# A change to a kernel

A Trainium2 kernel in raw Bass. Each change is traced through the code before it is run; then its result is given, and at the end why.

## The inputs

The reference program's inputs, by name, type and shape:

~~~text
x: float32 [16, 256, 256]
ctx_1024: float32 [16, 256, 256]
L0_attn_w_attn: float32 [768, 256]
L0_attn_w_proj: float32 [256, 256]
L0_xattn_W_diff: float32 [256, 256]
L0_xattn_b_diff: float32 [256]
L0_xattn_ln_g: float32 [256]
L0_xattn_ln_b: float32 [256]
L0_xattn_W1: float32 [1024, 256]
L0_xattn_b1: float32 [1024]
L0_xattn_W2: float32 [256, 1024]
L0_xattn_b2: float32 [256]
L0_ffn_w_router: float32 [256]
L0_ffn_W_qkv: float32 [768, 256]
L0_ffn_W_out: float32 [256, 256]
L0_ffn_g1: float32 [256]
L0_ffn_g2: float32 [256]
L0_ffn_W1: float32 [682, 256]
L0_ffn_W2: float32 [682, 256]
L0_ffn_W3: float32 [256, 682]
~~~

## The kernel

This version passes the check below. Parts that the changes do not touch are left out, as marked.

~~~python
from contextlib import ExitStack
import numpy as np
import concourse.bass as bass
from concourse import mybir
F32 = mybir.dt.float32
F32R = mybir.dt.float32r
BF16 = mybir.dt.bfloat16
ALU = mybir.AluOpType
ACT = mybir.ActivationFunctionType
AX = mybir.AxisListType
B, T, D = 16, 256, 256
P = 128
TT = T // P
DC = D // P
NH, HD = 16, 16
# ... lines 16 to 20 left out
LN_EPS, RMS_EPS, DEN_EPS, PROB_EPS = 1e-5, 1e-6, 1e-6, 1e-8
NEG = -3.0e38
NRAW = 3
ROW = D * TT
CONST = {}
# ... lines 26 to 49 stand in the diff
FIRST = STEPS[0][0]
WEIGHTS_AT = {(0, FIRST): 3} | {(0, f"a_scput_{g}"): 1 for g in range(1, 8)} | {(1, FIRST): 1, (1, "b_pnorm"): 1,
              (1, "b_sid"): 1}
# ... lines 53 to 55 left out
        self.sem, self.per_row = sem, per_row
    def __call__(self, b, k=None):
        return self.sem, b * self.per_row + (self.per_row if k is None else k)
def first(b):
    return isinstance(b, int) and b == 0
def rounds(eng, steps, weights=None):
    def one(i, outside=True):
        for name, skew in STEPS:
            if weights and outside and (i, name) in WEIGHTS_AT:
                weights(WEIGHTS_AT[i, name])
            if name in steps and not (outside and not 0 <= i - skew < B):
                steps[name](i - skew)
    for i in range(FILL):
        one(i)
    with eng.bass.Fori(FILL, B, engines=(eng.engine,), hint_back_edge=True) as i:
# ... lines 71 to 77 stand in the diff
            return ctx.enter_context(nc.sbuf_tensor(name, shape, dt))
        def sig(name, per_row=1):
            return Signal(ctx.enter_context(nc.semaphore(name)), per_row)
        const = sb("const", [P, NCONST])
        C = {n: const[:, s] for n, s in CONST.items()}
        tri, neg_mask = C["tri_ones"][:, 0:P], C["neg_mask"]
# ... lines 84 to 95 left out
        def pair(name, shape):
            return sb(name + "_hi", shape, F32R), sb(name + "_lo", shape, F32R)
        wa = pair("w_attn", [P, DC, 3 * D])
        wp = pair("w_proj", [P, DC, D])
        wd = sb("w_diff", [P, DC, D])
# ... lines 101 to 105 left out
        w3 = pair("w_ffn_3", [P, FFP // P, D])
        wcqk = sb("w_ffn_qk", [P, DC, 2 * D])
        xin = sb("x_in", [P, TT, D])
        a_norm = sb("a_norm", [P, TT, D])
        a_tr = pair("a_tr", [P, DC, T])
# ... lines 111 to 121 stand in the diff
        x1 = sb("x1", [P, TT, D])
# ... lines 123 to 129 stand in the diff
        b_f1 = sb("b_f1", [P, TT, D])
        b_s0 = pair("b_s0", [P, 512])
        b_s1 = pair("b_s1", [P, 512])
        b_s2 = pair("b_s2", [P, 512])
# ... lines 134 to 154 left out
        before = sb("before", [P, 3 * T], BF16)
# ... lines 156 to 173 left out
        c_r1 = sb("c_rms1", [P, TT])
# ... lines 175 to 181 left out
        bank = [ctx.enter_context(nc.psum_tensor(f"bank{n}", [P, 512], F32)) for n in range(8)]
        a0, a1, a2, b0, b1, c0, c1, c2 = bank
# ... lines 184 to 193 left out
        ]
        LOADS_A, LOADS_B = 3, 4
        FOLD = {LOADS_A + k: k for k in range(DC)}
# ... lines 197 to 218 stand in the diff
        b_pairtp, b_pairput, b_sid, b_sexp = sig("b_pairtp", 2), sig("b_pairput", 2), sig("b_sid"), sig("b_sexp")
        b_fd, b_zinv, b_fput = sig("b_fd", TT), sig("b_zinv", TT), sig("b_fput", TT)
        b_fmean, b_frstd, b_fnormed, b_fb2, b_htp, b_hhi, b_hlo = (
            sig("b_fmean", 2 * TT), sig("b_frstd", 2), sig("b_fnormed", TT), sig("b_fb2"), sig("b_htp"),
            sig("b_hhi"), sig("b_hlo"))
        b_up, b_gelu, b_ghi, b_glo, b_down = sig("b_up", 4), sig("b_gelu", 8), sig("b_ghi", 4), sig("b_glo", 4), sig("b_down", 4)
        b_o, b_omean, b_orstd, b_onormed, b_done = (
            sig("b_o"), sig("b_omean", 2 * TT), sig("b_orstd", 2), sig("b_onormed", TT), sig("b_done", TT))
        c_mean, c_rstd, c_normed, c_rms1 = sig("c_mean", 2 * TT), sig("c_rstd", 2), sig("c_normed", TT), sig("c_rms1", 4)
        c_rscore, c_sbc, c_before, c_rank, c_rkput, c_sels, c_selu, c_nsel, c_ob = (
            sig("c_rscore", TT), sig("c_sbc"), sig("c_before", 4), sig("c_rank"), sig("c_rkput"), sig("c_sels", TT),
            sig("c_selu", TT + 1), sig("c_nsel"), sig("c_ob", TT))
        c_ht, c_hput, c_qk, c_v, c_qkput, c_vput = (
            sig("c_ht"), sig("c_hput"), sig("c_qk"), sig("c_v"), sig("c_qkput", 3), sig("c_vput", 2))
        c_score, c_max, c_exp, c_etp, c_etput, c_att = (
            sig("c_score", 2), sig("c_max", 4), sig("c_exp", 16), sig("c_etp", 4), sig("c_etput", 4), sig("c_att"))
        c_o, c_xo, c_h2put, c_h2rms, c_h2tp, c_h2hi, c_h2lo = (
            sig("c_o", 2), sig("c_xo"), sig("c_h2put", 2), sig("c_h2rms", 4), sig("c_h2tp"), sig("c_h2hi"), sig("c_h2lo"))
        c_gu, c_tanh, c_gate, c_gtp, c_gthi, c_gtlo, c_ff, c_y, c_scat, c_done = (
            sig("c_gu", 3), sig("c_tanh", 2), sig("c_gate", 4), sig("c_gtp", 2), sig("c_gthi", 2), sig("c_gtlo", 2),
            sig("c_ff"), sig("c_y"), sig("c_scat"), sig("c_done"))
# ... lines 240 to 246 stand in the diff
        def flat(a):
            return a.rearrange("p a b -> p (a b)")
        def heads(a):
            return a.rearrange("p (h q) -> p h q", h=4)
# ... lines 251 to 255 left out
        def _(sp):
            sp.dma_start(const[:, :], consts).then_inc(const_in.sem, 16)
            sp.dma_start(xin[:, :, :], x_rows[0]).then_inc(x_in.sem, 16)
# ... lines 259 to 264 stand in the diff
            sp.dma_start(wcv[:, :, :], w_cv).then_inc(w_plain.sem, 16)
            sp.dma_start(wo[:, :, :], w_out).then_inc(w_plain.sem, 16)
            sp.dma_start(wd[:, :, :], w_diff).then_inc(wd_in.sem, 16)
            def next_x(b):
                sp.wait_ge(*a_normed(b))
                sp.sem_inc(passed.sem, 1)
                sp.wait_ge(*a_kept(b))
                sp.sem_inc(passed.sem, 1)
# ... lines 273 to 281 stand in the diff
                sp.dma_start(out_rows[b], ob[:, :, :]).then_inc(out_done.sem, 16)
# ... lines 283 to 297 stand in the diff
        @block.gpsimd
        def _(pool):
            nc.gpsimd.memset(ones_bf[:, :], 1.0).then_inc(ones_set.sem, 1)
# ... lines 301 to 303 left out
            def power(b, source, in_, eps, out_, done):
                pool.wait_ge(*source(b))
                pool.sem_inc(passed.sem, 1)
                nc.gpsimd.tensor_scalar(out_, in_, eps, None, ALU.add).then_inc(done.sem, 1)
                pool.wait_ge(*done(b, 1))
                nc.gpsimd.tensor_tensor(out_, out_, C["minus_half"][:, 0:out_.shape[1]], ALU.pow).then_inc(done.sem, 1)
            def a_rstd_(b):
                power(b, a_mean, a_mv[:, :, 1], LN_EPS, a_rs[:, :], a_rstd)
            def a_kept_(b):
                if not first(b):
                    pool.wait_ge(*b_kept(b - 1))
                    pool.wait_ge(*b_normed(b - 1))
# ... lines 316 to 336 stand in the diff
            def b_rstd_(b):
                power(b, b_mean, b_mv[:, :, 1], LN_EPS, b_rs[:, :], b_rstd)
            def b_kept_(b):
                pool.wait_ge(*a_done(b))
                if not first(b):
                    pool.wait_ge(*c_ob(b - 1))
                else:
                    pool.wait_ge(vec_in.sem, 48)
                add_bc(x2[:, :, :], x1[:, :, :], ln_b_bc).then_inc(b_kept.sem, 1)
            def b_qb_(b):
                pool.wait_ge(*b_normed(b))
                if not first(b):
                    pool.wait_ge(*b_o(b - 1))
                add_bc(qb[:, :, :], qc[:, 0:TT, :], b_diff_bc).then_inc(b_qb.sem, 1)
# ... lines 351 to 366 left out
            def c_rms1_(b):
# ... lines 368 to 374 left out
                pool.wait_ge(*c_rms1(b, 3))
                if not first(b):
                    pool.wait_ge(*c_sels(b - 1))
                nc.gpsimd.tensor_tensor(c_r1[:, :], c_ms[:, :], C["minus_half"], ALU.pow).then_inc(c_rms1.sem, 1)
            def c_h2rms_(b):
                pool.wait_ge(*c_h2put(b))
                pool.sem_inc(passed.sem, 1)
                nc.gpsimd.tensor_scalar(c_r2[:, :], c_sq2[:, :], RMS_EPS, None, ALU.add).then_inc(c_h2rms.sem, 1)
                pool.wait_ge(*c_h2rms(b, 1))
                nc.gpsimd.tensor_tensor(c_r2[:, :], c_r2[:, :], C["minus_half"][:, 0:1], ALU.pow).then_inc(c_h2rms.sem, 1)
                pool.wait_ge(*c_h2rms(b, 2))
                pool.sem_inc(passed.sem, 1)
                nc.gpsimd.tensor_scalar(c_r2h[:, :], c_r2[:, :], 0.5, None, ALU.mult).then_inc(c_h2rms.sem, 1)
# ... lines 388 to 394 stand in the diff
            def copy(out_, in_, done, scale=1.0):
                act_in(out_, in_, ACT.Copy, scale=scale).then_inc(done.sem, 1)
            upcoming = iter(range(len(loads)))
# ... lines 398 to 412 left out
            def a_thi_(b):
# ... lines 414 to 417 left out
            def a_qout_(b):
                act_e.wait_ge(*a_qk(b, 1))
                act_in(a_e0[:, :], a1[:, :], ACT.Exp).then_inc(a_qout.sem, 1)
                act_in(flat(qT[:, :, :]), a1[:, :], ACT.Relu).then_inc(a_qout.sem, 1)
            def a_kout_(b):
                act_e.wait_ge(*a_qk(b))
                act_in(a_e1[:, :], a2[:, :], ACT.Exp).then_inc(a_kout.sem, 1)
                act_in(flat(kT[:, :, :]), a2[:, :], ACT.Relu).then_inc(a_kout.sem, 1)
            def a_vput_(b):
                act_e.wait_ge(*a_val(b))
                for m in range(2):
                    for t in range(TT):
                        copy(parity(vM[m][:, t, :], m), parity(a0[:, t * D:(t + 1) * D], m), a_vput)
# ... lines 431 to 459 stand in the diff
            def tanh_sums(s, done):
                for n in range(s, s + TT):
                    act_in(prob[:, n, :], qc[:, n, :], ACT.Tanh, accum_out=b_sum[:, n:n + 1]).then_inc(done.sem, 1)
            def b_tanhk_(b):
                act_e.wait_ge(*ctx_in_s(b))
# ... lines 465 to 468 left out
            def b_tanhq_(b):
                act_e.wait_ge(*b_normed(b))
# ... lines 471 to 474 left out
            def b_log_(b):
# ... lines 476 to 490 left out
            def gelu(j):
                def step(b):
                    act_e.wait_ge(*b_up(b, j + 1))
                    if j >= 2:
                        act_e.wait_ge(*b_glo(b, j - 1))
                    for n in range(2):
                        f = 2 * j + n
                        act_in(prob[:, 2 * (j % 2) + n, :], b0[:, n * T:(n + 1) * T], ACT.Gelu,
                               bias=b1p[:, f:f + 1]).then_inc(b_gelu.sem, 1)
                return step
            def gelu_hi(j):
                def step(b):
                    act_e.wait_ge(*b_gelu(b, 2 * j + 2))
                    if j >= 2:
                        act_e.wait_ge(*b_down(b, j - 1))
                    copy((b_s2, b_s1)[j % 2][0][:, :], flat(prob[:, 2 * (j % 2):2 * (j % 2) + 2, :]), b_ghi)
# ... lines 507 to 519 left out
            def c_exp_(g):
                def step(b):
                    act_e.wait_ge(*c_max(b, g + 1))
                    if g >= 2:
                        act_e.wait_ge(*c_etp(b, g - 1))
                    for j in range(4):
                        n = 4 * g + j
                        act_in(c_e[g % 2][:, j * R:(j + 1) * R], (c1, c2)[g % 2][:, j * R:(j + 1) * R], ACT.Exp,
                               bias=c_nmax[:, n:n + 1]).then_inc(c_exp.sem, 1)
                return step
            def c_etput_(g):
                def step(b):
                    act_e.wait_ge(*c_etp(b, g + 1))
                    copy(c_et[g], c0[:, :], c_etput)
# ... lines 534 to 539 left out
            def c_h2hi_(b):
                act_e.wait_ge(*c_h2tp(b))
                copy(flat(c_hs[0][:, :, :]), c0[:, 0:D], c_h2hi)
            def c_tanh_(j):
                def step(b):
                    gate_bank, _, _, n = GATE[j]
                    act_e.wait_ge(*c_gu(b, j + 1))
                    if j == 0:
                        act_e.wait_ge(*c_h2rms(b, 3))
                    act_in(c_e[j][:, 0:n], gate_bank[:, 0:n], ACT.Tanh, scale=c_r2h[:, 0:1]).then_inc(c_tanh.sem, 1)
                return step
            def c_gthi_(j):
                def step(b):
                    act_e.wait_ge(*c_gtp(b, j + 1))
# ... lines 554 to 560 stand in the diff
                   | {f"c_tanh_{j}": c_tanh_(j) for j in range(2)} | {f"c_gthi_{j}": c_gthi_(j) for j in range(2)},
                   split_weights)
        @block.vector
        def _(dve):
            ts, tt, stt = nc.vector.tensor_scalar, nc.vector.tensor_tensor, nc.vector.scalar_tensor_tensor
            upcoming = iter(range(len(loads)))
            def split_weights(count):
                for _ in range(count):
# ... lines 569 to 571 left out
                    if loads[n][3:]:
                        stt(loads[n][2][1], full, loads[n][3], high, ALU.mult, ALU.subtract).then_inc(raw_lo.sem, 1)
                    else:
                        tt(loads[n][2][1], full, high, ALU.subtract).then_inc(raw_lo.sem, 1)
            def low(out_, full, high, done):
                tt(out_, full, high.bitcast(F32), ALU.subtract).then_inc(done.sem, 1)
# ... lines 578 to 589 left out
            def a_mean_(b):
# ... lines 591 to 594 left out
            def a_normed_(b):
# ... lines 596 to 599 left out
            def a_tlo_(b):
                dve.wait_ge(*a_thi(b))
                low(flat(a_tr[1][:, :, :]), a0[:, :], flat(a_tr[0][:, :, :]), a_tlo)
            def phi(out_, e, done):
                stt(out_, e, 1.0, out_, ALU.min, ALU.add).then_inc(done.sem, 1)
            def a_phi_q_(b):
                dve.wait_ge(*a_qout(b))
                phi(flat(qT[:, :, :]), a_e0[:, :], a_phi)
            def a_phi_k_(b):
                dve.wait_ge(*a_kout(b))
                phi(flat(kT[:, :, :]), a_e1[:, :], a_phi)
            def a_sput_(b):
# ... lines 612 to 638 stand in the diff
                dve.wait_ge(*a_kept(b))
                tt(flat(x1[:, :, :]), flat(x1[:, :, :]), a1[:, :], ALU.add).then_inc(a_done.sem, 1)
            def b_mean_(b):
                dve.wait_ge(*a_done(b))
                if first(b):
                    dve.wait_ge(vec_in.sem, 48)
                    dve.wait_ge(b1_fold.sem, DC)
                    tt(b1p[:, :], b0[:, 0:MLP // P], b1_col, ALU.add).then_inc(b1_ready.sem, 1)
                if not first(b):
                    dve.wait_ge(*b_normed(b - 1))
# ... lines 649 to 695 left out
            def gelu_lo(j):
                def step(b):
                    hi, lo = (b_s2, b_s1)[j % 2]
                    dve.wait_ge(*b_ghi(b, j + 1))
                    low(lo[:, :], flat(prob[:, 2 * (j % 2):2 * (j % 2) + 2, :]), hi[:, :], b_glo)
# ... lines 701 to 771 left out
            def c_max_(g):
                def step(b):
                    dve.wait_ge(*c_score(b, g // 2 + 1))
                    nc.vector.tensor_reduce(c_nmax[:, 4 * g:4 * g + 4], heads((c1, c2)[g % 2][:, :]), axis=AX.X,
                                            op=ALU.max, negate=True).then_inc(c_max.sem, 1)
# ... lines 777 to 785 left out
            def c_gate_(j):
                def step(b):
                    gate_bank, up_bank, at, n = GATE[j]
                    half = c_e[j][:, 0:n]
                    dve.wait_ge(*c_tanh(b, j + 1))
                    stt(half, half, 1.0, gate_bank[:, 0:n], ALU.add, ALU.mult).then_inc(c_gate.sem, 1)
                    dve.wait_ge(*c_gate(b, 2 * j + 1))
                    if j:
                        dve.wait_ge(*c_gu(b))
                    else:
                        dve.wait_ge(*c_h2rms(b))
                    stt(act[:, at:at + n], half, c_r2q[:, 0:1], up_bank[:, 0:n], ALU.mult, ALU.mult) \
                        .then_inc(c_gate.sem, 1)
                return step
            def c_gtlo_(j):
                def step(b):
                    dve.wait_ge(*c_gthi(b, j + 1))
                    low(flat(act_t[1][:, 3 * j:3 * j + 3, :]), G_BANK[j][:, 0:3 * P],
                        flat(act_t[0][:, 3 * j:3 * j + 3, :]), c_gtlo)
                return step
            def c_y_(b):
                dve.wait_ge(*c_ff(b))
                dve.wait_ge(*c_h2put(b))
                tt(c_h2[:, :], c1[:, 0:D], c_h2[:, :], ALU.add).then_inc(c_y.sem, 1)
            def c_done_(b):
                dve.wait_ge(*c_scat(b))
                dve.wait_ge(*c_ob(b))
                tt(flat(ob[:, :, :]), flat(ob[:, :, :]), c2[:, :], ALU.add).then_inc(c_done.sem, 1)
            for buf in (*vM, *cv):
                nc.vector.memset(buf[:], 0.0).then_inc(v_zero.sem, 1)
            nc.vector.memset(vp[:, :, D:D + 1], -1.0).then_inc(v_zero.sem, 1)
            dve.wait_ge(v_zero.sem, 5)
# ... lines 818 to 824 stand in the diff
                              c_sel_, c_selu_, c_ob_, c_o_, c_h2lo_, c_y_, c_done_)
                   | {f"a_scput_{g}": a_scput_(g) for g in range(8)}
                   | {f"b_glo_{j}": gelu_lo(j) for j in range(4)} | {f"c_max_{g}": c_max_(g) for g in range(4)}
# ... lines 828 to 830 left out
        def _(pe):
            mm = nc.tensor.matmul
            PASSES = ((0, 0), (0, 1), (1, 0))
# ... lines 834 to 838 left out
            def transposes(bank_, src, n_out, n_in):
                for o in range(n_out):
                    for i in range(n_in):
                        at = (o * n_in + i) * P
                        last = nc.tensor.transpose(bank_[:, at:at + P], src[:, i, o * P:(o + 1) * P], ident)
                return last
# ... lines 845 to 847 left out
            def a_tp_(b):
# ... lines 849 to 858 left out
            def a_q_(b):
# ... lines 860 to 862 left out
                if not first(b):
                    pe.wait_ge(*a_done(b - 1))
                by_features(0, a1).then_inc(a_qk.sem, 1)
            def a_k_(b):
                by_features(1, a2).then_inc(a_qk.sem, 1)
            def a_val_(b):
                weights(b, LOADS_A)
                pe.wait_ge(*a_thi(b))
                pe.wait_ge(*a_tlo(b))
                for t in range(TT):
                    last = split_product(a0[:, t * D:(t + 1) * D], lambda p, k: a_tr[p][:, k, t * P:(t + 1) * P],
                                         lambda p, k: wa[p][:, k, 2 * D:3 * D], DC)
                last.then_inc(a_val.sem, 1)
# ... lines 876 to 946 stand in the diff
            def a_proj_(b):
                pe.wait_ge(*a_yhi(b))
                pe.wait_ge(*a_ylo(b))
# ... lines 950 to 952 left out
                last.then_inc(a_proj.sem, 1)
            upcoming = iter(range(len(loads)))
            def fold_bias(count):
                for _ in range(count):
                    n = next(upcoming)
                    if n in FOLD:
                        pe.wait_ge(vec_in.sem, 48)
                        pe.wait_ge(raw_in[n % NRAW].sem, 16 * (n // NRAW + 1))
                        for f in range(MLP // P):
                            last = mm(b0[:, f:f + 1], raw[:, n % NRAW, f * P:(f + 1) * P],
# ... lines 963 to 977 stand in the diff
                    pe.wait_ge(*b_o(b - 1))
                for t in range(TT):
                    for k in range(DC):
                        last = mm(b1[:, t * D:(t + 1) * D], b_f1[:, k, t * P:(t + 1) * P], wd[:, k, :], start=k == 0,
                                  stop=k == DC - 1)
# ... lines 983 to 989 stand in the diff
                pe.wait_ge(*b_vq(b))
                transposes(b1, b_f1, DC, TT).then_inc(b_pairtp.sem, 1)
            def b_sid_(b):
# ... lines 993 to 997 left out
                last.then_inc(b_sid.sem, 1)
            def b_fd_(b):
                pe.wait_ge(*b_sexp(b))
# ... lines 1001 to 1005 left out
            def b_htp_(b):
                pe.wait_ge(*b_fnormed(b))
                transposes(b0, prob, DC, TT).then_inc(b_htp.sem, 1)
            def mlp_up(j):
                def step(b):
                    if j == 0:
                        weights(b, LOADS_A + LOADS_B)
                        pe.wait_ge(*b_hhi(b))
                        pe.wait_ge(*b_hlo(b))
                    else:
                        pe.wait_ge(*b_gelu(b, 2 * j))
                    for n in range(2):
                        f = 2 * j + n
                        last = split_product(b0[:, n * T:(n + 1) * T], lambda p, k: w1[p][:, k, f * P:(f + 1) * P],
                                             lambda p, k: b_s0[p][:, k * T:(k + 1) * T], DC)
                    last.then_inc(b_up.sem, 1)
                return step
            def mlp_down(j):
                def step(b):
                    part = (b_s2, b_s1)[j % 2]
                    if j == 0:
                        pe.wait_ge(*b_fput(b))
                    pe.wait_ge(*b_ghi(b, j + 1))
                    pe.wait_ge(*b_glo(b, j + 1))
                    for t in range(TT):
                        for a, (p, q) in enumerate(PASSES):
                            for n in range(2):
                                last = mm(b1[:, t * D:(t + 1) * D], part[p][:, n * T + t * P:n * T + (t + 1) * P],
                                          w2[q][:, 2 * j + n, :], start=j == 0 and t == 0 and a == 0 and n == 0,
                                          stop=j == 3 and a == 2 and n == 1, skip_group_check=True)
                    last.then_inc(b_down.sem, 1)
                return step
            def c_sbc_(b):
# ... lines 1039 to 1044 left out
            def c_rank_(b):
# ... lines 1046 to 1057 left out
            def c_ht_(b):
# ... lines 1059 to 1064 left out
            def c_qk_(b):
# ... lines 1066 to 1075 left out
            def c_v_(b):
# ... lines 1077 to 1082 left out
            def c_score_(p):
                def step(b):
# ... lines 1085 to 1100 left out
            def c_etp_(g):
                def step(b):
                    pe.wait_ge(*c_exp(b, 4 * g + 4))
                    if g == 0:
                        pe.wait_ge(*c_vput(b))
                    else:
                        pe.wait_ge(*c_etput(b, g))
                    for j in range(4):
                        last = nc.tensor.transpose(c0[:, j * R:(j + 1) * R], c_e[g % 2][:, j * R:(j + 1) * R], ident)
                    last.then_inc(c_etp.sem, 1)
                return step
            def c_att_(b):
# ... lines 1113 to 1122 left out
            def c_xo_(b):
# ... lines 1124 to 1134 left out
            def c_h2tp_(b):
# ... lines 1136 to 1143 left out
            def c_gu_0_(b):
# ... lines 1145 to 1155 left out
            def c_gtp_(j):
                def step(b):
                    pe.wait_ge(*c_gate(b, 2 * j + 2))
                    for f in range(3):
                        at = (3 * j + f) * P
                        last = nc.tensor.transpose(G_BANK[j][:, f * R:(f + 1) * R], act[:, at:at + P], ident)
                    last.then_inc(c_gtp.sem, 1)
                return step
            def c_ff_(j):
                def step(b):
                    pe.wait_ge(*c_gthi(b, j + 1))
                    pe.wait_ge(*c_gtlo(b, j + 1))
                    if j == 0:
                        pe.wait_ge(*c_gate(b))
                    for a, (p, q) in enumerate(PASSES):
                        for k in range(3 * j, 3 * j + 3):
                            last = mm(c1[:, 0:D], act_t[p][:, k, :], w3[q][:, k, :], start=j == 0 and a == 0 and k == 0,
                                      stop=j == 1 and a == 2 and k == 5, skip_group_check=True)
                    if j:
                        last.then_inc(c_ff.sem, 1)
                return step
            def c_scat_(b):
                pe.wait_ge(*c_y(b))
                for t in range(TT):
                    last = mm(c2[:, t * D:(t + 1) * D], sel_t[:, t * P:(t + 1) * P], c_h2[:, :], start=True, stop=True)
                last.then_inc(c_scat.sem, 1)
# ... lines 1182 to 1190 stand in the diff
                   fold_bias)
def constants():
    p = np.arange(P)
    t = np.arange(T)
# ... lines 1195 to 1199 left out
    c[:, CONST["tie_mask"]] = np.concatenate([p[:, None] < t[None], P + p[:, None] > t[None]], 1)
    c[:, CONST["iota"]] = p[:, None]
    c[:, CONST["iota_row"]] = p[None]
    c[:, CONST["den_ones"]] = np.repeat(np.arange(2 * 32) // HD % 2 == np.arange(2 * 32) // 32, 1)[None]
# ... lines 1204 to 1211 stand in the diff
    from concourse.bass_utils import run_bass_kernel_spmd
    a = {k: np.asarray(v) for k, v in inputs.items()}
    def by_input(w, n_in):
        return np.ascontiguousarray(w.T.reshape(n_in, P, w.shape[0]).transpose(1, 0, 2))
# ... lines 1216 to 1219 left out
    gu = np.concatenate([a["L0_ffn_W1"], a["L0_ffn_W2"]], 0)
    by_row = [a[f"L0_{n}"] for n in ("xattn_ln_g", "xattn_ln_b", "xattn_b2", "xattn_b_diff", "ffn_w_router")]
    by_col = [a[f"L0_{n}"] for n in ("xattn_ln_g", "xattn_ln_b", "ffn_g1", "ffn_g2", "xattn_b1")]
# ... lines 1223 to 1228 stand in the diff
        "w_a": by_input(a["L0_attn_w_attn"], DC),
        "w_proj": by_input(a["L0_attn_w_proj"], DC).reshape(P, -1),
        "w_diff": by_input(a["L0_xattn_W_diff"], DC),
        "w_1": by_input(a["L0_xattn_W1"], DC),
# ... lines 1233 to 1245 left out
~~~

## The check

Each version is built for the chip and then run in the instruction-level simulator with its race detector on. The run must end, and the outputs must be finite and agree with the reference within bounds. A version can fail by a data race, a semaphore race, a deadlock, NaN or inf, wrong values, a read of memory that it has not written, or a refusal by the build. The simulator fills memory that was never written with NaN and refuses most reads of bytes that still belong to an earlier tile. The race detector takes semaphore waits and drains, with what follows from them, as order. Queue order serves between TensorE's matmuls and transposes, except in the row-tile case below; on another engine it does not order a compute instruction's write after an earlier compute instruction's read, whatever the distance. It also counts as data races, when nothing orders them, two engines on one PSUM bank and 32-partition quadrant, reads included; two matmuls from different row tiles of one tiling mode into one bank and quadrant; and two Pool instructions in which different Q7 cores both read or both write the same 16 partitions, the cores being counted from each operand's start partition. A wait on an engine's compute instruction covers its earlier compute instructions. Most reads of SBUF or PSUM bytes last written under another tensor's name are refused, padding included.

## Change 1, to the kernel above

~~~diff
--- before.py
+++ after.py
@@ -26,24 +26,24 @@
 _at = 0
 for _name, _n in (("ident2", TT * T), ("tri_ones", T), ("neg_mask", P), ("head_block", P),
                   ("tie_mask", TT * T), ("iota", 1), ("iota_row", P), ("den_ones", 2 * 32), ("even", 1), ("odd", 1),
-                  ("minus_half", TT), ("prob_bias", 1), ("chunk_heads", NH // DC)):
+                  ("minus_half", TT), ("den_eps", 1)):
     CONST[_name] = slice(_at, _at + _n)
     _at += _n
 NCONST = _at
 ORDER = """
-c_score_0+ c_hput+ b_frstd+ b_sexp+ c_selu+ b_fd+ a_rstd c_ob+ c_h2rms+ a_dinv+ a_score_0+ c_qkput+ a_rtp+
-c_etp_0+ c_max_0+ c_max_1+ a_khi+ b_fput+ c_vput+ c_score_1+ a_score_1+ b_fmean+ c_etp_1+ a_att_0+ a_mask+
-a_scput_0+ b_htp+ c_exp_0+ c_exp_1+ a_scput_1+ c_etput_0+ a_ylo+ c_max_2+ b_fnormed+ c_etp_2+ a_scput_2+
-a_scput_3+ a_dput+ b_hlo+ a_att_1+ c_max_3+ b_fb2+ b_rstd a_scput_4+ a_scput_5+ a_mean c_o+ a_score_2+ b_up_0+
-c_etp_3+ a_scput_6+ a_att_2+ c_att+ a_scput_7+ c_etput_1+ b_glo_0+ a_score_3+ c_h2lo+ a_y+ b_qb c_exp_2+
-b_up_1+ b_hhi+ b_orstd+ c_xo+ b_glo_1+ a_att_3+ c_etput_2+ c_exp_3+ c_h2tp+ a_normed c_etput_3+ c_rstd
-c_gate_0+ b_gelu_0+ b_ghi_0+ a_done+ b_glo_2+ b_up_2+ b_mean c_gu_0+ b_glo_3+ b_gelu_1+ c_gate_1+ a_tlo
-b_normed c_gu_1+ c_h2put+ b_ghi_1+ c_h2hi+ a_yhi+ b_gelu_2+ b_down_0+ c_rms1 c_tanh_0+ a_proj+ b_up_3+
-b_down_1+ c_gtlo_0+ a_tp b_o+ b_ghi_2+ c_gu_2+ b_omean+ c_gtp_0+ b_down_2+ b_down_3+ c_gtp_1+ c_gtlo_1+
-b_onormed+ b_pnorm b_done+ b_gelu_3+ b_ghi_3+ a_thi b_kept a_val c_tanh_1+ c_ff_0+ c_y+ c_mean a_q a_qlo
-c_gthi_0+ b_diff b_tanhk c_ff_1+ a_klo a_k c_gthi_1+ b_tanhq a_vput a_rden b_ctp c_scat+ a_qout a_phi_q a_kout
-c_done+ b_ctput a_phi_k b_v c_normed a_ktp b_log c_rscore b_dtp c_sbc a_kput b_vput c_before b_dput a_ksum
-c_rank a_state b_rput b_rtp b_ratio b_vq c_ht c_sel b_sid a_kq a_qhi c_qk a_sput c_v a_kept a_den
+a_dput+ a_dinv+ c_score_0+ c_hput+ b_frstd+ b_sexp+ c_selu+ b_fd+ a_rstd c_ob+ c_h2rms+ a_score_0+ c_qkput+
+c_etp_0+ c_max_0+ c_max_1+ b_fput+ c_vput+ c_score_1+ a_score_1+ b_fmean+ c_etp_1+ a_scput_0+ b_htp+ c_exp_0+
+c_exp_1+ a_scput_1+ c_etput_0+ a_ylo+ c_max_2+ b_fnormed+ c_etp_2+ a_scput_2+ a_scput_3+ a_att_0+ b_hlo+
+c_max_3+ b_fb2+ b_rstd a_scput_4+ a_scput_5+ a_mean c_o+ a_score_2+ b_up_0+ c_etp_3+ a_scput_6+ c_att+
+a_scput_7+ c_etput_1+ b_glo_0+ a_score_3+ a_att_1+ c_h2lo+ a_y+ b_qb c_exp_2+ b_up_1+ b_hhi+ b_orstd+ c_xo+
+b_glo_1+ c_etput_2+ c_exp_3+ c_h2tp+ a_normed c_etput_3+ c_rstd c_gate_0+ b_gelu_0+ b_ghi_0+ a_done+ b_glo_2+
+b_up_2+ b_mean c_gu_0+ b_glo_3+ b_gelu_1+ c_gate_1+ a_tlo b_normed c_gu_1+ c_h2put+ b_ghi_1+ c_h2hi+ a_yhi+
+b_gelu_2+ b_down_0+ c_rms1 c_tanh_0+ a_proj+ b_up_3+ b_down_1+ c_gtlo_0+ a_tp b_o+ b_ghi_2+ c_gu_2+ b_omean+
+c_gtp_0+ b_down_2+ b_down_3+ c_gtp_1+ c_gtlo_1+ b_onormed+ b_pnorm b_done+ b_gelu_3+ b_ghi_3+ a_thi b_kept
+a_val c_tanh_1+ c_ff_0+ c_y+ c_mean a_q c_gthi_0+ b_diff b_tanhk c_ff_1+ a_k c_gthi_1+ b_tanhq a_vput c_scat+
+a_qout a_phi_q a_kout c_done+ a_phi_k b_v c_normed a_ktp b_log c_rscore b_dtp c_sbc a_kput b_vput c_before
+b_dput c_rank a_mask a_csum a_kq a_den a_state b_rput b_rtp b_ratio b_vq c_ht c_sel b_sid c_qk a_sput c_v
+a_kept
 """.split()
 SKEW = {"a": 0, "b": 1, "c": 2}
 STEPS = [(name.rstrip("+"), SKEW[name[0]] + name.count("+")) for name in ORDER]
@@ -71,7 +71,7 @@
         one(i, outside=False)
     for i in range(B, B + FILL - 1):
         one(i)
-def decoder(nc, x, ctx_in, consts, vec_bc, vec_cols, w_a, w_proj, w_diff, w_1, w_2, w_cqk, w_cv, w_out, w_gu, w_3, out):
+def decoder(nc, x, ctx_in, ctx_t, consts, vec_bc, vec_cols, w_a, w_proj, w_diff, w_1, w_2, w_cqk, w_cv, w_out, w_gu, w_3, out):
     ctx = ExitStack()
     with ctx:
         def sb(name, shape, dt=F32):
@@ -111,11 +111,13 @@
         a_e0 = sb("a_e0", [P, 512])
         a_e1 = sb("a_e1", [P, 512])
         a_s1 = sb("a_s1", [P, 512])
-        q_hi, q_lo = a_e1[:, :], a_s1[:, :]
+        a_s2 = sb("a_s2", [P, 512])
+        a_s3 = sb("a_s3", [P, 512])
+        A_MASKED = (a_s1, a_s2, a_s3, a_e0)
         qT = sb("qT", [P, DC, T])
-        qM = pair("qT_by_parity", [P, DC, TT, 2, P])
+        qM = sb("qT_by_parity", [P, DC, TT, 2, P])
         kT = sb("kT", [P, DC, T])
-        k_tok = sb("k_tok", [P, TT, D])
+        k_tok = sb("k_tok_first", [P, D])
         vM = [sb("v_even", [P, TT, D]), sb("v_odd", [P, TT, D])]
         v0 = sb("v_first", [P, D])
         state = sb("state", [P, D])
@@ -123,7 +125,6 @@
         a_st = sb("a_st", [P, TT, 6])
         a_mv = sb("a_mv", [P, TT, 2])
         a_rs = sb("a_rs", [P, TT])
-        a_r = sb("a_r", [P, TT * NH])
         qc = sb("qc", [P, 2 * TT, D])
         prob = sb("prob", [P, 2 * TT, D])
         b_f0 = sb("b_f0", [P, TT, D])
@@ -197,22 +198,22 @@
         const_in, vec_in, w_plain, w_scaled = sig("const_in"), sig("vec_in"), sig("w_plain"), sig("w_scaled")
         raw_in = [sig(f"raw_in{n}") for n in range(NRAW)]
         raw_hi, raw_lo, ones_set, v_zero = sig("raw_hi"), sig("raw_lo"), sig("ones_set"), sig("v_zero")
-        x_in, ctx_in_s, out_done = sig("x_loaded", 16), sig("ctx_loaded", 16), sig("out_stored", 16)
+        x_in, ctx_in_s, ctx_t_in, out_done = (sig("x_loaded", 16), sig("ctx_loaded", 16), sig("ctx_t_loaded", 16),
+                                               sig("out_stored", 16))
         a_mean, a_rstd, a_normed, a_kept = sig("a_mean", 2 * TT), sig("a_rstd", 2), sig("a_normed", TT), sig("a_kept")
         a_tp, a_thi, a_tlo, a_qk, a_qout, a_kout, a_phi, a_mask = (
             sig("a_tp"), sig("a_thi"), sig("a_tlo"), sig("a_qk", 2), sig("a_qout", 2), sig("a_kout", 2),
-            sig("a_phi", 2), sig("a_mask", 4))
-        a_partshi, a_partslo = sig("a_partshi", 2), sig("a_partslo", 2)
-        a_val, a_vput, a_ktp, a_kput, a_state, a_sput, a_ksum, a_kq, a_den, a_dinv, a_rden, a_rtp, a_dput = (
+            sig("a_phi", 2), sig("a_mask", 2))
+        a_val, a_vput, a_ktp, a_kput, a_state, a_sput, a_csum, a_kq, a_den, a_dput, a_dinv = (
             sig("a_val"), sig("a_vput", 2 * TT + 1), sig("a_ktp"), sig("a_kput"), sig("a_state"),
-            sig("a_sput"), sig("a_ksum"), sig("a_kq"), sig("a_den"), sig("a_dinv", 2), sig("a_rden"), sig("a_rtp"), sig("a_dput"))
+            sig("a_sput"), sig("a_csum", DC), sig("a_kq"), sig("a_den"), sig("a_dput"), sig("a_dinv"))
         a_score, a_scput, a_att, a_y, a_yhi, a_ylo, a_proj, a_done = (
-            sig("a_score", 4), sig("a_scput", 8), sig("a_att", 4), sig("a_y"), sig("a_yhi"), sig("a_ylo"),
+            sig("a_score", 4), sig("a_scput", 8), sig("a_att", TT), sig("a_y"), sig("a_yhi"), sig("a_ylo"),
             sig("a_proj"), sig("a_done"))
         b_mean, b_rstd, b_normed, b_kept, b_qb = (sig("b_mean", 2 * TT), sig("b_rstd", 2), sig("b_normed", TT),
                                                   sig("b_kept"), sig("b_qb"))
         wd_in, b1_fold, b1_ready = sig("wd_in"), sig("b1_fold"), sig("b1_ready")
-        b_ctp, b_ctput, b_v, b_vput, b_vq = sig("b_ctp"), sig("b_ctput"), sig("b_v"), sig("b_vput"), sig("b_vq")
+        b_v, b_vput, b_vq = sig("b_v"), sig("b_vput"), sig("b_vq")
         b_tanhk, b_tanhq, b_scale_s, b_pnorm, b_diff, b_log, b_ratio = (
             sig("b_tanhk", TT), sig("b_tanhq", TT), sig("b_scale", 3), sig("b_pnorm", 4), sig("b_diff"), sig("b_log"),
             sig("b_ratio"))
@@ -240,7 +241,7 @@
         passed = sig("passed")
         def rows_of(t):
             return t.rearrange("(b t p) d -> b p t d", b=B, p=P)
-        x_rows, ctx_rows, out_rows = rows_of(x), rows_of(ctx_in), rows_of(out)
+        x_rows, ctx_rows, ctx_t_rows, out_rows = rows_of(x), rows_of(ctx_in), rows_of(ctx_t), rows_of(out)
         block = ctx.enter_context(nc.Block())
         def named(*steps):
             return {f.__name__.rstrip("_"): f for f in steps}
@@ -259,6 +260,7 @@
             for n in range(NRAW):
                 sp.dma_start(raw[:, n, 0:loads[n][1]], loads[n][0]).then_inc(raw_in[n].sem, 16)
             sp.dma_start(qc[:, TT:2 * TT, :], ctx_rows[0]).then_inc(ctx_in_s.sem, 16)
+            sp.dma_start(b_f1[:, :, :], ctx_t_rows[0]).then_inc(ctx_t_in.sem, 16)
             sp.dma_start(bc[:, :, :], vec_bc).then_inc(vec_in.sem, 16)
             sp.dma_start(cols[:, :], vec_cols).then_inc(vec_in.sem, 16)
             sp.dma_start(wcqk[:, :, :], w_cqk).then_inc(vec_in.sem, 16)
@@ -273,9 +275,12 @@
                 sp.dma_start(xin[:, :, :], x_rows[b + 1]).then_inc(x_in.sem, 16)
             def next_ctx(b):
                 sp.wait_ge(*b_tanhk(b))
-                sp.wait_ge(*b_ctp(b))
                 sp.sem_inc(passed.sem, 1)
                 sp.dma_start(qc[:, TT:2 * TT, :], ctx_rows[b + 1]).then_inc(ctx_in_s.sem, 16)
+            def next_ctx_t(b):
+                sp.wait_ge(*b_fd(b))
+                sp.sem_inc(passed.sem, 1)
+                sp.dma_start(b_f1[:, :, :], ctx_t_rows[b + 1]).then_inc(ctx_t_in.sem, 16)
             def store(b):
                 sp.wait_ge(*c_done(b))
                 sp.sem_inc(passed.sem, 1)
@@ -283,15 +288,19 @@
             next_x(0)
             next_x(1)
             next_ctx(0)
+            next_ctx_t(0)
             next_x(2)
             next_ctx(1)
             store(0)
             with sp.Fori(3, B - 1) as i:
+                next_ctx_t(i - 2)
                 next_x(i)
                 next_ctx(i - 1)
                 store(i - 2)
+            next_ctx_t(B - 3)
             next_ctx(B - 2)
             store(B - 3)
+            next_ctx_t(B - 2)
             store(B - 2)
             store(B - 1)
             sp.wait_ge(*out_done(B - 1))
@@ -316,21 +325,8 @@
                 pool.wait_ge(*x_in(b))
                 pool.sem_inc(passed.sem, 1)
                 nc.gpsimd.tensor_copy(x1[:, :, :], xin[:, :, :]).then_inc(a_kept.sem, 1)
-            def a_rden_(b):
-                pool.wait_ge(*a_dinv(b))
-                pool.sem_inc(passed.sem, 1)
-                pool.wait_ge(*a_mask(b))
-                pool.sem_inc(passed.sem, 1)
-                nc.gpsimd.tensor_copy(a_e1[:, :].rearrange("p (n e) -> p n e", e=HD),
-                                      a_r[:, :].unsqueeze(2).broadcast_to([P, TT * NH, HD])).then_inc(a_rden.sem, 1)
             def low(out_, full, high, done):
                 nc.gpsimd.tensor_tensor(out_, full, high.bitcast(F32), ALU.subtract).then_inc(done.sem, 1)
-            def a_qlo_(b):
-                pool.wait_ge(*a_partshi(b, 1))
-                low(q_lo, flat(qT[:, :, :]), q_hi, a_partslo)
-            def a_klo_(b):
-                pool.wait_ge(*a_partshi(b))
-                low(flat(a_tr[1][:, :, :]), flat(kT[:, :, :]), flat(a_tr[0][:, :, :]), a_partslo)
             def a_ylo_(b):
                 pool.wait_ge(*a_yhi(b))
                 low(flat(a_tr[1][:, :, :]), flat(a_norm[:, :, :]), flat(a_tr[0][:, :, :]), a_ylo)
@@ -388,7 +384,7 @@
                 pool.wait_ge(*c_h2rms(b, 3))
                 nc.gpsimd.tensor_tensor(c_r2q[:, :], c_r2h[:, :], c_r2[:, :], ALU.mult).then_inc(c_h2rms.sem, 1)
             rounds(pool, named(a_rstd_, a_kept_, b_rstd_, b_kept_, b_qb_, b_frstd_, b_fb2_, b_orstd_, c_rstd_,
-                               c_rms1_, c_h2rms_, a_rden_, a_ylo_, a_qlo_, a_klo_))
+                               c_rms1_, c_h2rms_, a_ylo_))
         @block.scalar
         def _(act_e):
             act_in = nc.scalar.activation
@@ -431,29 +427,17 @@
                 copy(v0[:, :], a0[:, 0:D], a_vput)
             def a_kput_(b):
                 act_e.wait_ge(*a_ktp(b))
-                copy(flat(k_tok[:, :, :]), a1[:, :], a_kput)
-            def a_qhi_(b):
+                copy(k_tok[:, :], a1[:, 0:D], a_kput)
+            def a_mask_(b):
                 act_e.wait_ge(*a_phi(b))
-                copy(q_hi.bitcast(F32R), flat(qT[:, :, :]), a_partshi)
-            def a_khi_(b):
-                act_e.wait_ge(*a_phi(b))
-                act_e.wait_ge(*a_val(b))
-                copy(a_tr[0][:, :, :], kT[:, :, :], a_partshi)
-            def a_mask_(b):
-                act_e.wait_ge(*a_partslo(b, 1))
-                for part in range(2):
-                    for m, mask in enumerate(("even", "odd")):
-                        copy(qM[part][:, :, :, m, :],
-                             (q_hi, q_lo)[part].rearrange("p (c t q) -> p c t q", c=DC, t=TT), a_mask, C[mask])
+                for m, mask in enumerate(("even", "odd")):
+                    copy(qM[:, :, :, m, :], qT[:, :, :].rearrange("p c (t q) -> p c t q", t=TT), a_mask, C[mask])
             def a_dput_(b):
-                act_e.wait_ge(*a_rtp(b))
-                copy(a_e1[:, :], a0[:, :], a_dput)
+                act_e.wait_ge(*a_den(b))
+                act_in(a_e1[:, :], a0[:, :], ACT.Identity, bias=C["den_eps"]).then_inc(a_dput.sem, 1)
             def a_yhi_(b):
                 act_e.wait_ge(*a_y(b))
                 copy(a_tr[0][:, :, :], a_norm[:, :, :], a_yhi)
-            def b_ctput_(b):
-                act_e.wait_ge(*b_ctp(b))
-                copy(flat(b_f1[:, :, :]), b0[:, :], b_ctput)
             def b_vput_(b):
                 act_e.wait_ge(*b_v(b))
                 copy(vp[:, :, 0:D], b1[:, :].rearrange("p (t d) -> p t d", t=TT), b_vput)
@@ -554,7 +538,7 @@
                     copy(flat(act_t[0][:, 3 * j:3 * j + 3, :]), G_BANK[j][:, 0:3 * P], c_gthi)
                 return step
             act_e.wait_ge(const_in.sem, 16)
-            rounds(act_e, named(a_thi_, a_qout_, a_kout_, a_vput_, a_kput_, a_mask_, a_qhi_, a_khi_, a_dput_, a_yhi_, b_ctput_, b_vput_, b_tanhk_, b_tanhq_, b_log_,
+            rounds(act_e, named(a_thi_, a_qout_, a_kout_, a_vput_, a_kput_, a_mask_, a_dput_, a_yhi_, b_vput_, b_tanhk_, b_tanhq_, b_log_,
                                 b_dput_, b_rput_, b_sexp_, b_hhi_, c_hput_, c_qkput_, c_vput_, c_h2put_, c_h2hi_)
                    | {f"b_gelu_{j}": gelu(j) for j in range(4)} | {f"b_ghi_{j}": gelu_hi(j) for j in range(4)}
                    | {f"c_exp_{g}": c_exp_(g) for g in range(4)} | {f"c_etput_{g}": c_etput_(g) for g in range(4)}
@@ -612,27 +596,30 @@
                 dve.wait_ge(*a_state(b))
                 tt(state[:, :].rearrange("p (c e) -> p c e", c=DC), a2[:, 0:D].rearrange("p (c e) -> p c e", c=DC),
                    C["head_block"].unsqueeze(1).broadcast_to([P, DC, P]), ALU.mult).then_inc(a_sput.sem, 1)
+            def a_csum_(b):
+                dve.wait_ge(*a_phi(b))
+                for c in range(DC):
+                    nc.vector.tensor_tensor_scan(a_e1[:, c * T:(c + 1) * T], kT[:, c, :], kT[:, c, :], 0.0, ALU.add,
+                                                 ALU.max).then_inc(a_csum.sem, 1)
             def a_kq_(b):
-                dve.wait_ge(*a_ksum(b))
-                tt(a_e0[:, :], a0[:, :], flat(qT[:, :, :]), ALU.mult).then_inc(a_kq.sem, 1)
+                dve.wait_ge(*a_csum(b))
+                tt(a_e0[:, :], a_e1[:, :], flat(qT[:, :, :]), ALU.mult).then_inc(a_kq.sem, 1)
             def a_dinv_(b):
-                dve.wait_ge(*a_den(b))
-                ts(a_r[:, :], a0[:, 0:TT * NH], DEN_EPS, None, ALU.add).then_inc(a_dinv.sem, 1)
-                dve.wait_ge(*a_dinv(b, 1))
-                nc.vector.reciprocal(a_r[:, :], a_r[:, :]).then_inc(a_dinv.sem, 1)
+                dve.wait_ge(*a_dput(b))
+                nc.vector.reciprocal(a_e1[:, :], a_e1[:, :]).then_inc(a_dinv.sem, 1)
             def a_scput_(g):
                 def step(b):
                     dve.wait_ge(*a_score(b, g // 2 + 1))
-                    if g == 1:
+                    if g == 3:
                         dve.wait_ge(*a_den(b))
-                    if g >= 2:
-                        dve.wait_ge(*a_att(b, g // 2))
-                    tt(heads((a_s1, a_e0)[g % 2][:, :]), heads((a1, a2)[g % 2][:, :]),
+                    if g >= 4:
+                        dve.wait_ge(*a_att(b, 1))
+                    tt(heads(A_MASKED[g % 4][:, :]), heads((a1, a2)[g % 2][:, :]),
                        tri.unsqueeze(1).broadcast_to([P, 4, P]), ALU.mult).then_inc(a_scput.sem, 1)
                 return step
             def a_y_(b):
                 dve.wait_ge(*a_att(b))
-                dve.wait_ge(*a_dput(b))
+                dve.wait_ge(*a_dinv(b))
                 tt(flat(a_norm[:, :, :]), a0[:, :], a_e1[:, :], ALU.mult).then_inc(a_y.sem, 1)
             def a_done_(b):
                 dve.wait_ge(*a_proj(b))
@@ -818,7 +805,7 @@
             dve.wait_ge(const_in.sem, 16)
             nc.vector.tensor_copy(ident_bf[:, :], ident).then_inc(v_zero.sem, 1)
             nc.vector.tensor_copy(mask_bf[:, :], neg_mask).then_inc(v_zero.sem, 1)
-            rounds(dve, named(a_mean_, a_normed_, a_tlo_, a_phi_q_, a_phi_k_, a_sput_, a_kq_, a_dinv_, a_y_,
+            rounds(dve, named(a_mean_, a_normed_, a_tlo_, a_phi_q_, a_phi_k_, a_sput_, a_csum_, a_kq_, a_dinv_, a_y_,
                               a_done_, b_mean_, b_normed_, b_pnorm_, b_vq_, b_diff_, b_ratio_, b_fput_,
                               b_fmean_, b_fnormed_, b_hlo_, b_o_,
                               b_omean_, b_onormed_, b_done_, c_mean_, c_normed_, c_rscore_, c_before_,
@@ -876,71 +863,54 @@
             def a_ktp_(b):
                 pe.wait_ge(*a_phi(b))
                 pe.wait_ge(*a_qout(b))
-                transposes(a1, kT, TT, DC).then_inc(a_ktp.sem, 1)
-            def a_ksum_(b):
-                pe.wait_ge(*a_kput(b))
-                pe.wait_ge(*a_vput(b))
-                for c in range(DC):
-                    cs = slice(c * P, (c + 1) * P)
-                    mm(a0[:, c * T:(c + 1) * T], k_tok[:, 0, cs], C["tri_ones"], start=True, stop=False)
-                    last = mm(a0[:, c * T + P:(c + 1) * T], k_tok[:, 1, cs], tri, start=False, stop=True)
-                last.then_inc(a_ksum.sem, 1)
+                transposes(a1, kT, 1, DC).then_inc(a_ktp.sem, 1)
             def a_state_(b):
                 pe.wait_ge(*a_kput(b))
                 pe.wait_ge(*a_vput(b))
                 pe.wait_ge(*a_kout(b))
                 for c in range(DC):
                     cs = slice(c * P, (c + 1) * P)
-                    last = mm(a2[:, cs], k_tok[:, 0, cs], v0[:, cs], start=True, stop=True)
+                    last = mm(a2[:, cs], k_tok[:, cs], v0[:, cs], start=True, stop=True)
                 last.then_inc(a_state.sem, 1)
             def a_den_(b):
                 pe.wait_ge(*a_kq(b))
-                for t in range(TT):
-                    for c in range(DC):
-                        last = mm(a0[:, t * NH + c * NH // DC:t * NH + (c + 1) * NH // DC],
-                                  a_e0[:, c * T + t * P:c * T + (t + 1) * P], C["chunk_heads"], start=True, stop=True)
+                pe.wait_ge(*a_vput(b))
+                for c in range(DC):
+                    last = mm(a0[:, c * T:(c + 1) * T], C["head_block"], a_e0[:, c * T:(c + 1) * T], start=True, stop=True)
                 last.then_inc(a_den.sem, 1)
-            def a_rtp_(b):
-                pe.wait_ge(*a_rden(b))
-                transposes(a0, a_e1[:, :].rearrange("p (t d) -> p t d", t=TT), DC, TT).then_inc(a_rtp.sem, 1)
             GROUP = ((0, 0), (0, 1), (1, 0), (1, 1))
             def a_score_(g):
                 def step(b):
                     t, groups = g // 2, (2 * g, 2 * g + 1)
                     if g == 0:
                         pe.wait_ge(*a_mask(b))
-                        pe.wait_ge(*a_partslo(b))
                         pe.wait_ge(*a_kput(b))
-                        pe.wait_ge(*a_vput(b))
                         pe.wait_ge(*a_sput(b))
                     else:
                         pe.wait_ge(*a_scput(b, 2 * g))
                     for c in range(DC):
-                        for a, (p, q) in enumerate(PASSES):
-                            for n in groups:
-                                r = 32 * (n % 4)
-                                last = mm((a1, a2)[n % 2][:, 2 * c * P:2 * (c + 1) * P],
-                                          a_tr[p][r:r + 32, c, t * P:(t + 1) * P],
-                                          qM[q][r:r + 32, c, t, :, :].rearrange("p m q -> p (m q)"), start=a == 0,
-                                          stop=a == 2)
+                        for n in groups:
+                            r = 32 * (n % 4)
+                            last = mm((a1, a2)[n % 2][:, 2 * c * P:2 * (c + 1) * P], kT[r:r + 32, c, t * P:(t + 1) * P],
+                                      qM[r:r + 32, c, t, :, :].rearrange("p m q -> p (m q)"), start=True, stop=True)
                     last.then_inc(a_score.sem, 1)
                 return step
-            def a_att_(g):
-                def step(b):
-                    t, groups = g // 2, (2 * g, 2 * g + 1)
-                    if g == 0:
+            def a_att_(t):
+                def step(b):
+                    if t == 0:
                         pe.wait_ge(*a_dput(b))
-                    pe.wait_ge(*a_scput(b, 2 * g + 2))
-                    if g == 2:
+                        pe.wait_ge(*a_vput(b))
+                    else:
                         for c in range(DC):
                             mm(a0[:, c * T + P:(c + 1) * T], state[:, c * P:(c + 1) * P], qT[:, c, P:2 * P],
                                start=c == 0, stop=False, skip_group_check=True)
+                    pe.wait_ge(*a_scput(b, 4 * t + 4))
                     for j, (c, m) in enumerate(GROUP):
-                        for n in groups:
-                            r = 32 * (n % 4)
+                        for n in range(4):
+                            r = 32 * n
                             last = mm(a0[r:r + 32, c * T + t * P:c * T + (t + 1) * P],
                                       vM[m][:, t, c * P + r:c * P + r + 32],
-                                      (a_s1, a_e0)[n % 2][:, j * P:(j + 1) * P], start=t == 0 and m == 0,
+                                      A_MASKED[n][:, j * P:(j + 1) * P], start=t == 0 and m == 0,
                                       stop=m == 1, skip_group_check=True)
                     last.then_inc(a_att.sem, 1)
                 return step
@@ -963,15 +933,8 @@
                                       ln_b_col[:, FOLD[n]:FOLD[n] + 1], start=FOLD[n] == 0 and f == 0,
                                       stop=FOLD[n] == DC - 1, skip_group_check=True)
                         last.then_inc(b1_fold.sem, 1)
-            def b_ctp_(b):
-                pe.wait_ge(*ctx_in_s(b))
-                if first(b):
-                    pe.wait_ge(b1_ready.sem, 1)
-                else:
-                    pe.wait_ge(*b_gelu(b - 1))
-                transposes(b0, qc[:, TT:2 * TT, :], DC, TT).then_inc(b_ctp.sem, 1)
             def b_v_(b):
-                pe.wait_ge(*b_ctput(b))
+                pe.wait_ge(*ctx_t_in(b))
                 if first(b):
                     pe.wait_ge(wd_in.sem, 16)
                 else:
@@ -983,7 +946,10 @@
                 last.then_inc(b_v.sem, 1)
             def b_dtp_(b):
                 pe.wait_ge(*b_diff(b))
-                pe.wait_ge(*b_ctput(b))
+                if first(b):
+                    pe.wait_ge(b1_ready.sem, 1)
+                else:
+                    pe.wait_ge(*b_gelu(b - 1))
                 transposes(b0, b_f0, DC, TT).then_inc(b_pairtp.sem, 1)
             def b_rtp_(b):
                 pe.wait_ge(*b_ratio(b))
@@ -1182,9 +1148,9 @@
             pe.wait_ge(const_in.sem, 16)
             pe.wait_ge(ones_set.sem, 1)
             pe.wait_ge(v_zero.sem, 7)
-            rounds(pe, named(a_tp_, a_q_, a_k_, a_val_, a_ktp_, a_ksum_, a_state_, a_den_, a_rtp_, a_proj_, b_ctp_, b_v_, b_dtp_, b_rtp_, b_sid_, b_fd_, b_htp_, c_sbc_, c_rank_, c_ht_, c_qk_, c_v_, c_att_, c_xo_, c_h2tp_, c_scat_, c_gu_0_,
+            rounds(pe, named(a_tp_, a_q_, a_k_, a_val_, a_ktp_, a_state_, a_den_, a_proj_, b_v_, b_dtp_, b_rtp_, b_sid_, b_fd_, b_htp_, c_sbc_, c_rank_, c_ht_, c_qk_, c_v_, c_att_, c_xo_, c_h2tp_, c_scat_, c_gu_0_,
                              c_gu_1_, c_gu_2_)
-                   | {f"a_score_{g}": a_score_(g) for g in range(4)} | {f"a_att_{g}": a_att_(g) for g in range(4)}
+                   | {f"a_score_{g}": a_score_(g) for g in range(4)} | {f"a_att_{t}": a_att_(t) for t in range(TT)}
                    | {f"b_up_{j}": mlp_up(j) for j in range(4)} | {f"b_down_{j}": mlp_down(j) for j in range(4)}
                    | {f"c_score_{g}": c_score_(g) for g in range(2)} | {f"c_etp_{g}": c_etp_(g) for g in range(4)}
                    | {f"c_gtp_{j}": c_gtp_(j) for j in range(2)} | {f"c_ff_{j}": c_ff_(j) for j in range(2)},
@@ -1204,8 +1170,7 @@
     even = (p // HD % 2 == 0).astype(np.float32)[:, None]
     c[:, CONST["even"]], c[:, CONST["odd"]] = even, 1 - even
     c[:, CONST["minus_half"]] = -0.5
-    c[:, CONST["prob_bias"]] = 0.5
-    c[:, CONST["chunk_heads"]] = p[:, None] // HD == np.arange(NH // DC)[None]
+    c[:, CONST["den_eps"]] = DEN_EPS
     return c
 def kernel(**inputs):
     import concourse.bacc as bacc
@@ -1223,6 +1188,7 @@
     arrays = {
         "x": a["x"].reshape(B * T, D),
         "ctx": a["ctx_1024"].reshape(B * T, D),
+        "ctx_t": np.ascontiguousarray(a["ctx_1024"].transpose(0, 2, 1)).reshape(B * D, T),
         "consts": constants(),
         "vec_bc": np.ascontiguousarray(np.broadcast_to(np.stack(by_row)[None], (P, 5, D))),
         "vec_cols": np.ascontiguousarray(np.concatenate([column(v) for v in by_col], 1)),
~~~

### Trace

1. The diff, in its order.
- CONST drops `prob_bias` and `chunk_heads`, and gains `den_eps`. ORDER is rewritten, and its first step is now `a_dput+`.
- `decoder` gains `ctx_t`, loaded into `b_f1` with semaphore `ctx_t_in`.
- Buffers: `a_s2` and `a_s3` are new. `qM` becomes a single F32 tensor, `k_tok` is [P, D], and `a_r` is gone.
- Signals: `a_mask` 2, `a_csum` DC, `a_att` TT, `a_dput` and `a_dinv` 1. `b_ctp`, `b_ctput`, `a_rtp`, `a_rden`, `a_ksum` and the parts signals go.
- SP: `next_ctx` loses one wait and `next_ctx_t` is added. Pool loses three steps.
- ACT: `a_kput` copies 256 columns, `a_mask` reads `qT`, and `a_dput` is Identity with bias.
- DVE: scan into `a_e1`, product into `a_e0`, reciprocal in `a_e1`, and four masked-score buffers.
- PE: `a_ktp` is halved, `a_den` uses `head_block`, the scores are plain fp32, and `a_att` runs once per token tile. `b_v` and `b_dtp` have new waits.
- Host: array `ctx_t` and constant `den_eps`.

2. Space per partition. Two score buffers add 4096 bytes. `qM` was a pair of 1024-float tensors, so dropping one saves 4096. `k_tok` saves 1024 and `a_r` saves 128, so the total falls.

3. Does `ctx_t` have the layout that `b_v` wants? The host array is [B*D, T]. `rows_of` gives [b, p, t, d] with 2 chunks of 128 features and 256 tokens. `b_f1[:, k, t*P:(t+1)*P]` is thus feature chunk k over token tile t, as the old `transposes(b0, qc[:, TT:2*TT, :], DC, TT)` left it. The dict order x, ctx, ctx_t, consts agrees with the signature; the call itself is in left-out lines.

4. Who orders the `b_f1` refill? `next_ctx_t(b)` waits `b_fd(b)`, the full count of 2 per row. PE issues `b_v(b)`, `b_rtp(b)` and `b_fd(b)` in that order, so the wait covers the printed PE reads. The readers and writers in `b_ratio` and `b_fput` are left out. The old `b_ctput(b+1)` came behind `b_gelu(b)`, a later point than `b_fd(b)`, so a use of `b_f1` in `b_fput` would be exposed. The printed lines show none: `b_htp` transposes `prob`. This stays the riskiest unseen place.

5. SP order and deadlock. The prologue waits `b_tanhk(0)`, `b_fd(0)` (round 2, early), then `a_kept(2)` at the end of round 2, `b_tanhk(1)`, and `c_done(0)` in round 3. Trip i=3 waits `b_fd(1)` and loads row 2 for `b_v(2)` in round 3. The preceding `store(0)` needs `c_done(0)`, whose `c_scat` stands before `b_v` on PE. Trip i=8 does ctx_t 7, x 9, ctx 8 and store 6. Trip 14 does ctx_t 13, x 15, ctx 14, store 12. The tail runs `next_ctx_t(13)`, `next_ctx(14)`, `store(13)`, `next_ctx_t(14)`, which loads row 15 in round 16, where `b_v(15)` is. The counts reach 16*16 and no refill precedes the wait on the one before, so `ctx_t_in` has no ambiguous increment.

6. Dropped `b_ctp` wait in `next_ctx`. The PE read of `qc[:, TT:2*TT]` is gone, and `b_tanhk(b)` at full count covers ACT's read. Bank b0: `b_dtp` now waits `b1_ready` for row 0 and `b_gelu(b-1)` later, which are the last readers of b0 before it. `b_v` writes b1, with the `b_o(b-1)` wait kept.

7. The life of `a_e1`. ACT Exp writes it and `a_phi_k` reads it. `a_csum` waits the full `a_phi`, and `a_kq` waits the full `a_csum`, which is 2. `a_dput` waits `a_den`, which waits `a_kq`. `a_dinv` waits `a_dput`, and `a_y` waits `a_dinv`. The next `a_kout` waits `a_qk(b+1)`, behind `a_done(b)`. Every reuse has a semaphore, including same-engine ones.

8. Is the scan the prefix sum? Its step is (k + s) max k with s starting at 0. k = min(exp,1)+relu is nonnegative, so the result is k + s. It runs over all 256 tokens in each chunk, as the two triangular matmuls did. `head_block` then sums over a head and repeats the sum on its feature rows, which is the [feature, token] layout of the attention output in a0. The bias adds DEN_EPS before the reciprocal.

9. Bank a0. `a_den` waits `a_kq` and `a_vput`, the latter covering ACT's reads of a0. `a_att_0` waits `a_dput`, so the denominator has been read.

10. Accumulation flags in a0, t=0. For c=0, m=0 starts in each quadrant and m=1 adds. Then c=1, m=0 starts and clears the bits of c=0, whose sum is already complete. For t=1 the state matmul c=0 starts over four quadrants, c=1 overwrites on clear bits, and all eight value matmuls per chunk add. The PSUM page of the Trainium skill gives exactly this clear-bits rule, with the data kept, so tile 0's columns survive. The sums hold.

11. Row tiles in the scores. g=0 puts rows 0 to 31 into a1 and 32 to 63 into a2. g=1 puts rows 64 to 95 into a1, after `a_scput(b, 2)`. Inside one step each bank sees one row tile. Before g=0, `a_kput` and `a_sput` free a1 and a2 from the full-row transposes and state matmul.

12. Masked buffers. g=3 writes `a_e0` after `a_den`. g=4 to 7 wait `a_att(b,1)` = 2b+1, which follows all four tile-0 reads. `a_att_1` waits `a_scput(b, 8)`. For the next row, `a_score` follows `a_att_1(b-1)` on PE, and the wait on it covers the earlier reads.

13. `k_tok`: `transposes(a1, kT, 1, DC)` fills columns 0 to 255 with token tile 0 by both chunks, and ACT copies 0:D. `a_state` needs only that tile. The removed `a_ksum` was the user of tile 1.

14. Does ORDER lock? PE runs score_0, etp_0, c_score_1, score_1, etp_1, htp, etp_2, att_0, score_2, up_0, etp_3, c_att, score_3, att_1. DVE runs max_0, max_1, fput, fmean, scput_0, scput_1, max_2, fnormed, scput_2, scput_3, hlo, max_3, scput_4. ACT runs exp_0, exp_1, etput_0, etput_1, exp_2, hhi, etput_2, exp_3. `b_hlo` waits `b_hhi`, which needs htp, etp_1 and max_2, all reachable. `a_att_0` needs scput_3, ahead of `b_hlo`'s followers. `c_h2lo` on DVE follows scput_7, so att_1, up_1 and c_xo can run and ACT reaches `c_h2hi`. Pool's `a_ylo` sits behind `c_h2rms`, which needs only `c_h2put`. No cycle appears.

15. `a_tr` and `a_norm`: `a_yhi` follows `a_y`, which follows `a_att`, so PE's reads in `a_val` and `a_k` are over. The new scores read `kT` and `qM`, no longer `a_tr`. `qM` is rewritten only after `a_phi(b+1)`, behind `a_done(b)`.

16. Removed names. No printed line still uses `prob_bias`, `b_ctput` or `a_partslo`; the left-out lines cannot be checked.

17. Weighing. No printed chain breaks. The riskiest new access is the `b_f1` DMA, closed for the printed users by `sp.wait_ge(*b_fd(b))`, with a race there as the leftover possibility. The forecast is a pass.

Verdict before the run: it passes the check (chance of passing: 80 in 100).

### Result

The version passed the check.

## Why change 1 passed

A near version deadlocked:

~~~text
DeadlockException: Deadlock detected!
simulate(): machine quiescent with 15 timeline(s) still parked — deadlock:
  Core 0: SP waits for PL, PL waits for DVE, DVE waits for PE, PE waits for SP.
  The program has branches, so an instruction said to be still to come may never run.
  Core 0: SP is stuck at I-81 (EventSemaphore, just before kernel.py:275): a_kept (Sem118) is 2 and must be >= 3. PL I-248 (TensorCopy, kernel.py:32
~~~

From that version to this one:

~~~diff
--- before.py
+++ after.py
@@ -289,17 +289,17 @@
             next_x(1)
             next_ctx(0)
+            next_ctx_t(0)
             next_x(2)
-            next_ctx_t(0)
             next_ctx(1)
-            next_ctx_t(1)
             store(0)
             with sp.Fori(3, B - 1) as i:
+                next_ctx_t(i - 2)
                 next_x(i)
                 next_ctx(i - 1)
-                next_ctx_t(i - 1)
                 store(i - 2)
+            next_ctx_t(B - 3)
             next_ctx(B - 2)
+            store(B - 3)
             next_ctx_t(B - 2)
-            store(B - 3)
             store(B - 2)
             store(B - 1)
~~~

The easiest break is the order of loads on SP. In round 2, PE reaches `b_v` for row 1, whose `pe.wait_ge(*ctx_t_in(b))` needs the load issued by `next_ctx_t(0)`. `next_x(2)` waits for `a_kept(2)`. Pool's `a_kept(2)` waits for `b_kept(1)`, and `b_kept(1)` waits for `c_ob(0)`. `c_ob+` has offset 3 for the c rows, so DVE runs it in round 3, after round-2 work that needs PE steps behind `b_v(1)`: `a_sput(2)` waits for `a_state(2)`, and `a_state` stands after `b_v` in ORDER.

The near version put `next_x(2)` before `next_ctx_t(0)`. That closes the loop in the message: SP at `a_kept` "is 2 and must be >= 3", Pool on DVE, DVE on PE, PE on SP. The message is cut, so it does not show the exact DVE and PE instructions.

Here `next_ctx_t(0)` precedes `next_x(2)`. The loop keeps the relation with `next_ctx_t(i - 2)` before `next_x(i)`: that call loads row i-1, which `b_v(i-1)` needs before `c_ob(i-2)` can release `a_kept(i)`. The deciding rule comes from the code: SP blocks at each wait in program order, so a load must precede any SP wait that depends on it.

On a chip. No chip run of this version is shown, and a pass in the simulator leaves that open.

The trace in hindsight. The forecast was right. Step 5 took up the order of loads on SP; its row loads for trips 8 and 14 recount correctly. Its words "`a_kept(2)` at the end of round 2" are false: `b_kept(1)` waits for `c_ob(0)`, which DVE runs in round 3, so `a_kept(2)` completes only after that. The step therefore did not show why `next_ctx_t(0)` must come before `next_x(2)`. Step 14 followed engine queues within a round and left this cross-round chain out.

Steps 3, 4 and 16 rested partly on left-out lines: the call, the users of `b_f1` on DVE, and removed names. The pass settles those doubts for the checker. Step 17 ranked the `b_f1` refill race highest, while the near version's failure was load order.

To carry over. When a load is added to a queue that also waits on other engines, follow each earlier wait through its producers, including steps delayed into a later round, and check that none needs the new load.
